# A change to a kernel

A Trainium2 kernel in raw Bass. Each change is traced through the code before it is run; then its result is given, and at the end why.

## The inputs

From the reference program:

~~~python
kernel_name = 'mk_gnn_ffn_d1_gnn_r8_3ebd99'
~~~

The reference program's inputs, by name, type and shape:

~~~text
x: float32 [6250, 256]
src: int32 [206250]
dst: int32 [206250]
edge_weight: float32 [206250]
L0_gnn_W6: float32 [256, 256]
L0_gnn_b6: float32 [256]
L0_gnn_W7: float32 [256, 256]
L0_gnn_b7: float32 [256]
L0_gnn_Wp: float32 [256, 256]
L0_gnn_bp: float32 [256]
L0_ffn_gamma: float32 [256]
L0_ffn_beta: float32 [256]
L0_ffn_Wr: float32 [256, 8]
L0_ffn_br: float32 [8]
L0_ffn_W1: float32 [8, 256, 512]
L0_ffn_b1: float32 [8, 512]
L0_ffn_W2: float32 [8, 512, 256]
L0_ffn_b2: float32 [8, 256]
~~~

## The kernel

This version passes the check below. Parts that the changes do not touch are left out, as marked.

~~~python
from contextlib import ExitStack
import concourse.bass as bass
from concourse import mybir
F32 = mybir.dt.float32
BF16 = mybir.dt.bfloat16
I32 = mybir.dt.int32
U32 = mybir.dt.uint32
ALU = mybir.AluOpType
ACT = mybir.ActivationFunctionType
AX_X = mybir.AxisListType.X
RMAX = bass.bass_isa.ReduceOp.max
P = 128
TG = 8
# ... lines 14 to 18 left out
GPI = 8
# ... lines 20 to 23 left out
PT = 2
# ... lines 25 to 27 left out
CHUNKS = 24
# ... lines 29 to 35 left out
MERGED_PAIRS = 10, 11
PAIR_SLOTS, PAIR_EVERY = 4, 3
# ... lines 38 to 44 stand in the diff
HUGE_EW = 2.0 ** 40
def ceil_div(a, b):
    return -(-a // b)
class Links:
    def __init__(self, eng, sem):
        self.eng, self.sem, self.base, self.n = eng, sem, 0, 0
    def at(self, base):
        self.base, self.n = base, 0
        return self
    def __call__(self, ins, wait=None):
        self.n += 1
        ins.then_inc(self.sem, 1)
        if wait:
            wait(self.eng, self.sem, self.base + self.n)
        else:
            self.eng.wait_ge(self.sem, self.base + self.n)
def gnn_moe_kernel(nc, A):
    x, src, dst, ew = A["x"], A["src"], A["dst"], A["edge_weight"]
    out = A["out"]
    N, D = A["n_nodes"], x.shape[1]
    E8 = src.shape[1]
    NG = A["n_groups"]
    NE = A["n_experts"]
    H = A["hidden"]
    KD = D // P
    HC = H // P
    NIT = E8 // (TG * GPI)
    FULL, REM = NG // GPI, NG % GPI
    NPAIR = ceil_div(N, PT * P)
    NB = NPAIR * PT
    XB_ALL = ceil_div(N, P)
# ... lines 76 to 84 left out
    L1_GROUPS = NG - G0
# ... lines 86 to 91 left out
    XB = NB // X_LOADS
    with ExitStack() as ctx:
        def sb(name, shape, dt=F32):
            return ctx.enter_context(nc.sbuf_tensor(name, shape, dt))
        def sem(name):
            return ctx.enter_context(nc.semaphore(name))
# ... lines 98 to 103 left out
        FILL, TRASH = NE * CAP, NE * CAP + P
        sorted_x = nc.dram_tensor("sorted_x", (TRASH + PT * P, PAY), F32, kind="Internal").ap()
        acc = nc.dram_tensor("acc", (NB * P, D), F32, kind="Internal").ap()
# ... lines 107 to 123 left out
        b6c, b7c, gac, bec = (cols[:, KD * i:KD * (i + 1)] for i in range(4))
        b1c = cols[:, 4 * KD:]
        iota_f = sb("iota_f", [P, P])
# ... lines 127 to 129 left out
        ident = sb("ident", [P, P])
        zrow = sb("zrow", [P, 2, PT, ROW])
        zr_all = sb("zr_all", [P, 2 * PT * D])
        zr = zr_all[:, :].rearrange("p (a t n) -> p a t n", a=2, t=PT)
        hT = sb("hT", [P, KD, PT * P])
        pay0 = sb("pay0", [P, PAY])
        tok_i = sb("tok_i", [P, NB], I32)
# ... lines 137 to 143 stand in the diff
        mv = sb("mv", [P, NB, 2])
        rv = sb("rv", [P, 4, NB])
# ... lines 146 to 161 left out
        OHG_W = TG * WIN // 2
# ... lines 163 to 172 left out
        o_xp = o_ohg + OHG_W
        o_a = o_xp + XP_W
        o_sc = o_a + A_W
        def area(first, words):
            return arena[:, first:first + words]
# ... lines 178 to 217 left out
        def taker(first, last):
            at = [first]
# ... lines 220 to 256 left out
        valid = l2(PT)
        trash = l2(PT)
# ... lines 259 to 264 stand in the diff
        hs = moe(2, HC, P)
        xe = moe(XB_RING, PAY)
        xeT = moe(2, KD, P)
        w_e = moe(2, 1)
        row_e = moe(XB_RING, 1).bitcast(I32)
        ye = moe(2, D)
        n_blk = moe(NE)
# ... lines 272 to 279 stand in the diff
        exp_i = moe(P).bitcast(I32)
        fill_i = moe(NE).bitcast(I32)
# ... lines 282 to 291 left out
        bank = [ctx.enter_context(nc.psum_tensor(f"bank{i}", [P, 512], F32)) for i in range(8)]
        def split(ap, a):
            return ap.rearrange("p (a n) -> p a n", a=a)
        ps_do = bank[2][:, 0:3 * NB]
        ps_xT = split(bank[4][:, :], KD)
        ps_feat = split(bank[5][:, :], PT)
        ps_b = [bank[i][:, 0:KEYS] for i in (3, 4)]
        ps_ap = bank[2][:, 0:ROW]
        ps_seg = bank[0][:, 0:ROW]
        ps_z = bank[1][0:GROWS, 0:ROW]
        ps_T = split(bank[6][:, :], KD)
# ... lines 303 to 315 stand in the diff
        zero_made, l2_consts_in = sem("zero_made"), sem("l2_consts_in")
        iota_made, dve_setup, src_made = sem("iota_made"), sem("dve_setup"), sem("src_made")
# ... lines 318 to 329 left out
        applied, zcd_ready, zd_stored, zk_in = (
            sems(n, 2) for n in ("applied", "zcd_ready", "zd_stored", "zk_in"))
        chunk_in = sems("chunk_in", 2)
        gathered = sems("gathered", RING)
        ohg_ready, s_ready, c_ready, seg_done = (sem(n) for n in ("ohg_ready", "s_ready", "c_ready", "seg_done"))
        zs_ready, z_mm, zc_ready = sem("zs_ready"), sem("z_mm"), sem("zc_ready")
        z_stored = sems("z_stored", 2)
        z_in = [sems(f"z_in{L}_", 2) for L in range(2)]
# ... lines 338 to 340 left out
        xb_in, proj_mm, ln_links, x1_ready, u_ready, z_ready, zT_mm, zT_ready = (
            sem(n) for n in ("xb_in", "proj_mm", "ln_links", "x1_ready", "u_ready", "z_ready", "zT_mm", "zT_ready"))
        lg_mm, router_links, delta_ready, tanh_ready, wf_ready, wT_mm, wT_ready = (
            sem(n) for n in ("lg_mm", "router_links", "delta_ready", "tanh_ready", "wf_ready", "wT_mm", "wT_ready"))
        b2_mm, acc_ready, acc_stored, place_links, placed, mask_links = (
            sem(n) for n in ("b2_mm", "acc_ready", "acc_stored", "place_links", "placed", "mask_links"))
        sent = sem("sent")
        w1_in, w2_in = sem("w1_in"), sem("w2_in")
        count_links, counted, pay0_made, filled = (
            sem(n) for n in ("count_links", "counted", "pay0_made", "filled"))
        xe_in = sems("xe_in", XB_RING)
        w1_made, w2_made, cols_made, b1_made = (sem(n) for n in ("w1_made", "w2_made", "cols_made", "b1_made"))
        xe_T, xe_ready, h_mm, gelu_done, y_mm, y_ready, y_added = (
            sem(n) for n in ("xe_T", "xe_ready", "h_mm", "gelu_done", "y_mm", "y_ready", "y_added"))
# ... lines 355 to 362 left out
        SETUP_DONE = 1
# ... lines 364 to 369 stand in the diff
            return ap.unsqueeze(1).broadcast_to([P, n, ap.shape[-1]])
        def bc_in(ap, n):
            return ap.unsqueeze(2).broadcast_to([P, ap.shape[-1], n])
        def tiles(ap, it, s):
            return ap[:, bass.ds(it * (GPI * TG) + s * TG, TG)]
        def pair_rows(t, b):
            return t[bass.ds(b * (PT * P), PT * P), :].rearrange("(t p) n -> p t n", p=P)
        PAIRS_FROM = STATS_FROM + X_LOADS
        ONES = 2 * (FULL - PAIRS_FROM) - NPAIR
        NORM_SLOT, XT_SLOT, PRODUCT_SLOT, FEAT_SLOT = (0, 3), (3, 6), (2, 5), (5, 7)
        assert 0 <= ONES
        def degree_iterations(eng, f, between=None):
# ... lines 382 to 389 left out
            def twos(it):
                first = it * 2 - (2 * PAIRS_FROM + ONES)
# ... lines 392 to 450 left out
        STARTS = pair_starts()
# ... lines 452 to 457 stand in the diff
            for n in range(SLOTS):
                c, j = n // 4, n % 4
                f(n, c if c < CHUNKS else None, j, n if n < L1_GROUPS else None, STAGES_AT[n])
# ... lines 461 to 463 left out
        def _(sp):
# ... lines 465 to 475 left out
            def zero_fill(L, first):
                sp.dma_start(zsum[L][first, :], zero_rows).then_inc(z_stored[L], 16)
# ... lines 478 to 481 left out
            end, bulk = E8 - 1, P - 16
# ... lines 483 to 491 left out
            for i, loads in enumerate(again):
                sp.wait_ge(f_norm, ceil_div((i + 1) * E8, PT * D))
                for t, a in loads:
                    sp.dma_start(t, a).then_inc(late_in, 16)
            for i in range(TABLE0_PARTS):
                first, last = i * XB, min((i + 1) * XB, XB_ALL)
# ... lines 498 to 500 left out
            def store_group(L, n):
# ... lines 502 to 505 left out
                sp.dma_start(zsum[L][bass.ds(base, GROWS), :], zc[:, m % 2]).then_inc(z_stored[L], 16)
            def chunk_base(c):
                return sp.value_load(bc_i[0:1, c:c + 1], min_val=0, max_val=ZROWS - 2 * P)
            def store_rows(L, c):
                base = chunk_base(c)
                sp.wait_ge(zcd_ready[L], c + 1)
                if c:
                    sp.wait_ge(zd_stored[L], 16 * c)
                sp.dma_start(zsum[L][bass.ds(base, P), :], zcd[:, c % 2]).then_inc(zd_stored[L], 16)
# ... lines 515 to 522 left out
            def load_pair(L, b, slot, turn, made):
                if made is not None:
                    sp.wait_ge(zr_made[L], made)
                sp.dma_start(zrow[:, slot], pair_rows(zsum[L], b)).then_inc(z_in[L][slot], 16)
            def load_early(b):
                if b == EARLY_PAIRS:
                    sp.wait_ge(zd_stored[0], 16 * CHUNKS)
# ... lines 530 to 532 left out
            def store_table(b):
# ... lines 534 to 536 left out
                else:
                    sp.dma_start(pair_rows(table[1], b), xp[:, bass.ds(b * PT, PT)]).then_inc(p_stored, 16)
            def load_l2_consts():
                for t, a in ((wp, A["Wp"]), (wr, A["Wr"])):
                    sp.dma_start(t, a.rearrange("(k p) n -> p k n", p=P)).then_inc(l2_consts_in, 16)
                for t, a in ((b2s, A["b2"]), (br_bc, A["br"].broadcast_to([P, NE])),
                             (bp_bc, A["bp"].broadcast_to([P, D]))):
                    sp.dma_start(t, a).then_inc(l2_consts_in, 16)
            def load_x(i, b):
                sp.wait_ge(x1_ready, i)
                sp.dma_start(xin, pair_rows(x, b)).then_inc(xb_in, 16)
# ... lines 548 to 553 stand in the diff
                for L in range(2):
                    for i in range(2):
                        zero_fill(L, bass.ds(base + i * P, P))
# ... lines 557 to 567 left out
                def merge_rows(L):
                    sp.wait_ge(zd_stored[L], 16 * (CHUNKS - 1))
                    sp.wait_ge(z_stored[L], 16 * (ZERO_FILLS[L] + LOOP_GROUPS))
                    last_base = chunk_base(CHUNKS - 1)
                    sp.dma_start(zk[:, :], zsum[L][bass.ds(last_base, P), :]).then_inc(zk_in[L], 16)
                merge_rows(0)
                load_early(0)
                for k in range(TAIL):
                    if k == TAIL_FROM:
                        store_rows(0, CHUNKS - 1)
                        sp.wait_ge(applied[0], SLICES * CHUNKS)
# ... lines 579 to 589 left out
                def layer2_slot(n, c, j, g, stages):
                    for i, b, s in stages:
# ... lines 592 to 595 left out
                        else:
                            sp.wait_ge(z_stored[1], 16 * (ZERO_FILLS[1] + min(n, L1_GROUPS)))
                            if b in MERGED_PAIRS:
                                sp.wait_ge(zd_stored[1], 16 * CHUNKS)
                        load_pair(1, b, i % 2, i // 2, i - 1 if i > 1 else None)
                        load_x(i, b)
                    if c is not None and c and j == 0:
                        store_rows(1, c - 1)
                        if c + 1 < CHUNKS:
                            load_chunk(c + 1)
                    if g is not None:
                        store_group(1, g)
# ... lines 608 to 613 stand in the diff
                layer2_slots(layer2_slot)
            with sp.Else():
                for L in range(2):
# ... lines 617 to 630 left out
                    with sp.Fori(0, NPASS) as w:
# ... lines 632 to 636 left out
                        sp.dma_start(zsum[L][bass.ds(w * WIN, WIN), :], zk[0:WIN, :]).then_inc(pass_stored, 16)
# ... lines 638 to 644 left out
                load_l2_consts()
                with sp.Fori(0, NPAIR) as b:
# ... lines 647 to 666 stand in the diff
                         acc[0:whole, :].rearrange("(a r) n -> a (r n)", a=PARTS_OUT)).then_inc(out_stored, 16)
            sp.dma_start(out[whole:N, :], acc[whole:N, :]).then_inc(out_stored, 16)
            sp.wait_ge(out_stored, 32)
        @block.gpsimd
        def _(pool):
# ... lines 672 to 677 left out
            def gathers(L, n):
                m = L * L1_GROUPS + n
                r = m % RING
                if m >= RING:
                    pool.wait_ge(seg_done, m - RING + 1)
                for j in range(TG):
                    col = (G0 + n) * TG + j
                    pool.indirect_dma_start(gat[:, r, j, :], None, table[L],
                                            bass.IndirectOffsetOnAxis(ap=src_i[:, col:col + 1], axis=0)
                                            ).then_inc(gathered[r], 16)
            def send(i, slot, q):
                wait_apart(pool, placed, i + 1)
                if q == 0 or not isinstance(i, int) or i == NPAIR - 1:
# ... lines 691 to 696 stand in the diff
                pool.wait_ge(table_in[0], 16 * TABLE0_PARTS)
# ... lines 698 to 709 stand in the diff
                    pool.wait_ge(src_in, 16)
                    def one(g):
                        wait_apart(pool, idx_in, (g + L * GALL) * 16 + 16)
                        for j in range(TG):
                            pool.indirect_dma_start(gat[:, 0, j, :], None, table[L],
                                                    bass.IndirectOffsetOnAxis(ap=idx[:, j:j + 1], axis=0)
                                                    ).then_inc(e_gathered, 16)
                    with pool.Fori(0, GALL) as g:
                        one(g)
# ... lines 719 to 731 stand in the diff
            dve.memset(zrow[:, 0, 0, :], 0.0).then_inc(zero_made, 1)
            dve.memset(zc[:], 0.0)
# ... lines 734 to 736 left out
            dve.memset(pay0[:, :], 0.0)
# ... lines 738 to 740 left out
            dve.tensor_copy(iota_f[:, :], iota_i)
            dve.tensor_copy(iota_b[:, :], iota_i)
            dve.tensor_copy(iota_key[:, 0:KEYS], key_i)
# ... lines 744 to 750 stand in the diff
            dve.tensor_copy(iota_rep, bc_in(iota_f[:, :], TI))
            dve.wait_ge(src_in, 16)
# ... lines 753 to 757 left out
            for i in range(2):
                dve.wait_ge(part_made, i + 1)
                dve.tensor_tensor(rest[i], w_sb[:, :] if i == 0 else rest[0], w3[:, i, :],
                                  ALU.subtract).then_inc(rest_made, 1)
# ... lines 762 to 941 left out
            def tile_offsets(t):
                _, values = nc.values_load_multi_w_load_instructions(
                    off_i[0:1, t:t + LOADED], [mybir.EngineType.DVE], min_val=0, max_val=P,
                    skip_runtime_bounds_check_because="off_i is clamped to 0..P where it is made")
# ... lines 946 to 1029 left out
            def mask_rows():
                link = Links(dve, mask_links)
                first = float((NPAIR - 1) * PT * P)
# ... lines 1033 to 1041 left out
            def places(i, b, slot):
                place.at(i * PLACE_STEPS)
                dve.wait_ge(wT_mm, i + 1)
                place(dve.tensor_tensor(pos, ps_rank[:, 0:PT], bc_mid(next_of[:, :], PT), ALU.add), wait_apart)
# ... lines 1046 to 1051 left out
            def first_output(i):
                dve.wait_ge(b2_mm, i + 1)
                dve.tensor_tensor(xs, x1, ps_b2, ALU.add).then_inc(acc_ready, 1)
# ... lines 1055 to 1064 left out
            def layer2_slot(n, c, j, g, stages):
                if n + 1 < L1_GROUPS:
# ... lines 1067 to 1094 stand in the diff
                dve.tensor_copy(w1_e[:, j % 2].rearrange("p k h -> p (k h)"),
                                w1_sb[:, bass.ds(e, 1)].rearrange("p a n -> p (a n)")).then_inc(w1_made, 1)
                if j > 1:
                    dve.wait_ge(gelu_done, j - 1)
                dve.tensor_copy(b1_e[:, j % 2], b1c[:, bass.ds(e * HC, HC)]).then_inc(b1_made, 1)
                if j > 1:
                    dve.wait_ge(y_mm, j - 1)
                dve.tensor_copy(w2_e[:, j % 2].rearrange("p c n -> p (c n)"),
                                w2_sb[:, bass.ds(e, 1)].rearrange("p a n -> p (a n)")).then_inc(w2_made, 1)
                dve.wait_ge(xe_in[j % XB_RING], 16 * (j // XB_RING) + 16)
                if j > 1:
                    dve.wait_ge(y_ready, j - 1)
                dve.tensor_copy(w_e[:, j % 2], xe[:, j % XB_RING, bass.ds(e + D, 1)])
# ... lines 1108 to 1123 stand in the diff
                dve.memset(wbase, -float(WIN)).then_inc(pass_moved, 1)
                def before(w):
                    wait_apart(dve, pass_moved, w + M0 + 1)
                    dve.tensor_scalar(wbase, wbase, float(WIN), None, ALU.add).then_inc(pass_moved, 1)
# ... lines 1128 to 1140 left out
                def sums(g, n):
# ... lines 1142 to 1144 left out
                    link(dve.tensor_scalar(relw, tiles_of(rel, g), wbase[:, 0:1], None, ALU.subtract), wait_apart)
                    link(dve.tensor_tensor(oh_s, bc_mid(iota_f[:, 0:WIN], TG), bc_in(relw, WIN), ALU.is_equal),
                         wait_apart)
                    link(dve.tensor_tensor(prod, oh_s, bc_mid(di_bc, TG), ALU.mult), wait_apart)
                    link(dve.tensor_reduce(col8[:, 0], prod, AX_X, ALU.add), wait_apart)
                    link(dve.tensor_tensor(col8[:, 1], col8[:, 0], gat[:, 0, :, D], ALU.mult), wait_apart)
                    dve.tensor_scalar(col8[:, 2], gat[:, 0, :, D], 0.5, None, ALU.max).then_inc(e_t, 1)
                    wait_apart(dve, e_root, n + 1)
                    link(dve.reciprocal(col8[:, 5], col8[:, 3]), wait_apart)
                    link(dve.tensor_tensor(col8[:, 5], col8[:, 5], col8[:, 4], ALU.mult), wait_apart)
                    link(dve.tensor_tensor(col8[:, 5], col8[:, 5], tiles_of(w_sb, g), ALU.mult), wait_apart)
                    dve.tensor_tensor(s_mat[:, 1], oh_s, bc_in(col8[:, 5], WIN), ALU.mult).then_inc(e_s, 1)
                def after(w):
# ... lines 1158 to 1160 left out
                    dve.memset(zk[0:WIN, D:ROW], 1.0).then_inc(pass_out, 1)
                all_passes(dve, L, (degrees, sums), before, degrees_done, after)
            bad = flag(dve)
            with dve.If(bad < 1):
# ... lines 1165 to 1180 left out
                def merge_rows(L):
                    dve.wait_ge(applied[L], SLICES * CHUNKS)
                    dve.wait_ge(zk_in[L], 16)
                    dve.wait_ge(zd_stored[L], 16 * (CHUNKS - 2))
                    dve.tensor_tensor(zcd[:, (CHUNKS - 1) % 2], ps_ap, zk[:, :], ALU.add).then_inc(zcd_ready[L], 1)
                def tail_pair(b):
                    scale_pair(0, b, b, b % 2, b // 2, b - 1 if b > 1 else None, True)
                for k in range(TAIL):
# ... lines 1189 to 1191 left out
                    if k and n < L1_GROUPS:
                        next_matrix(0, n)
                    for b in TAIL_PAIRS[k]:
                        tail_pair(b)
                for b in range(LATE_PAIR, NPAIR):
# ... lines 1197 to 1202 stand in the diff
                                  bc_in(tmin_f.rearrange("p (q t) -> p q t", t=TQ)[:, :, 0], TQ),
                                  ALU.add).then_inc(late_used, 1)
# ... lines 1205 to 1211 left out
                with dve.Fori(0, NPAIR - 1) as b:
                    for s in range(PAIR_SLOTS):
# ... lines 1214 to 1221 stand in the diff
                r, n = s % RING, it * GPI + s
                act.wait_ge(deg_free, n + 1)
                for j in range(ACT_TILES):
                    last = act.activation(oh_lo[:, r, j // TI, :, j % TI], iota_f[:, :], ACT.Square, scale=-1.0,
                                          bias=src_lo_f[:, bass.ds(it * (GPI * TG) + s * TG + j, 1)])
# ... lines 1227 to 1229 left out
                act.activation(both, both, ACT.Relu, scale=-2.0, bias=1.0).then_inc(act_lo_ready, 1)
            def feature_copies(b, stage):
# ... lines 1232 to 1235 left out
                else:
                    act.wait_ge(f_mm, b + 1)
                    nt = blocks_of(b)
                    act.copy(xp[:, bass.ds(b * PT, nt), 0:D], ps_feat[:, 0:nt]).then_inc(f_feat, 1)
            def copy_sums(L, n):
                m = L * L1_GROUPS + n
                act.wait_ge(seg_done, m + 1)
                act.copy(zs[:, :], ps_seg).then_inc(zs_ready, 1)
            def copy_rows(L, n):
# ... lines 1245 to 1247 left out
                act.copy(zc[:, m % 2], ps_z).then_inc(zc_ready, 1)
# ... lines 1249 to 1281 left out
            def pair_out(b):
                act.wait_ge(p_mm, b + 1)
                for t in range(blocks_of(b)):
                    at = bass.ds(b * PT + t, 1)
# ... lines 1286 to 1292 left out
            def features_T(i):
                act.wait_ge(zT_mm, i + 1)
                act.wait_ge(lg_mm, i)
                for k in range(KD):
                    last = act.activation(xT[:, k], ps_zT[:, k], ACT.Identity, bias=bec[:, k:k + 1],
                                          scale=gac[:, k:k + 1])
                last.then_inc(zT_ready, 1)
            def half_tanh(i):
                act.wait_ge(delta_ready, i + 1)
                act.activation(dlt[:, 1, :], dlt[:, 0, :], ACT.Tanh, scale=0.5).then_inc(tanh_ready, 1)
# ... lines 1303 to 1313 left out
            def layer2_slot(n, c, j, g, stages):
                if j == 0 and 0 < n <= 4 * (CHUNKS - 1):
# ... lines 1316 to 1325 stand in the diff
                    if s == 2:
                        half_tanh(i)
            def block_T(j):
                act.wait_ge(xe_T, j + 1)
# ... lines 1330 to 1336 stand in the diff
                act.wait_ge(h_mm, j + 1)
                act.wait_ge(b1_made, j + 1)
                if j > 1:
                    act.wait_ge(y_mm, j - 1)
                for c in range(HC):
                    last = act.activation(hs[:, j % 2, c], ps_h[j % 2][:, c], ACT.Gelu, bias=b1_e[:, j % 2, c:c + 1])
                last.then_inc(gelu_done, 1)
            def block_out(j):
                act.wait_ge(y_mm, j + 1)
# ... lines 1346 to 1352 stand in the diff
                    act.dma_start(adj[:, c].rearrange("p h w -> p (h w)"), chunks[c * P:(c + 1) * P, :]
                                  ).then_inc(chunk_in[c], 16)
            def load_experts():
                act.wait_ge(applied[1], SLICES * CHUNKS)
                load_weights()
            def load_weights():
                for e in range(NE):
                    act.dma_start(w1_sb[:, e], A["W1"][:, e * KD * H:(e + 1) * KD * H]).then_inc(w1_in, 16)
                    act.dma_start(w2_sb[:, e], A["W2"][:, e * HC * D:(e + 1) * HC * D]).then_inc(w2_in, 16)
# ... lines 1362 to 1385 left out
            with act.If(bad < 1):
# ... lines 1387 to 1403 left out
                for k in range(TAIL):
                    n = LOOP_GROUPS + k
                    copy_sums(0, n)
                    if k == TAIL_FROM:
                        act.wait_ge(applied[0], SLICES * CHUNKS)
# ... lines 1409 to 1416 left out
            with act.Else():
# ... lines 1418 to 1437 left out
                with act.Fori(0, NPAIR) as b:
                    for s in range(PAIR_SLOTS):
# ... lines 1440 to 1452 stand in the diff
            def out_degrees(it, s):
# ... lines 1454 to 1485 left out
            def apply_step(L, c, step):
                if step == 0 and c:
                    pe.wait_ge(zcd_ready[L], c)
# ... lines 1489 to 1494 left out
            def sums(L, n):
# ... lines 1496 to 1499 left out
                pe.wait_ge(zs_ready, m)
# ... lines 1501 to 1504 left out
                last.then_inc(seg_done, 1)
            def combine(L, n):
                m = L * L1_GROUPS + n
                pe.wait_ge(zs_ready, m + 1)
                pe.wait_ge(c_ready, m + 1)
                pe.wait_ge(zc_ready, m)
# ... lines 1511 to 1514 left out
            def pair_T(L, b, slot):
                pe.wait_ge(zr_made[L], b + 1)
                pe.wait_ge(h_ready[L], b)
                for t in range(PT):
                    for k in range(KD):
                        last = pe.transpose(ps_T[:, k, t * P:(t + 1) * P], zr[:, slot, t, k * P:(k + 1) * P],
                                            ident[:, :])
                last.then_inc(T_mm[L], 1)
            def project(b, L, weights, to):
                pe.wait_ge(h_ready[L], b + 1)
# ... lines 1525 to 1531 stand in the diff
                                         stop=(k == KD - 1))
# ... lines 1533 to 1553 left out
            def ranks(i, slot):
# ... lines 1555 to 1561 left out
                for t in range(PT):
                    last = pe.transpose(ps_wT[:, t], zx[:, slot, t, D:D + NE], ident[:, :])
# ... lines 1564 to 1570 stand in the diff
            def stage_first(i, slot, s):
                if s == 0:
                    pair_T(1, i, slot)
                if s == 2:
                    normed_T(i, slot)
                if s == 3:
                    ranks(i, slot)
            def stage_last(i, s):
                if s == 0:
                    project(i, 1, wp, ps_proj)
                if s == 2:
                    logits(i)
# ... lines 1583 to 1588 stand in the diff
                if j == 0 and c is not None:
# ... lines 1590 to 1592 left out
                for i, _, s in stages[:1]:
                    stage_first(i, i % 2, s)
                if g is not None:
# ... lines 1596 to 1598 left out
                for i, _, s in stages[:1]:
                    stage_last(i, s)
# ... lines 1601 to 1612 stand in the diff
                pe.wait_ge(xe_ready, j + 1)
                if j > 1:
                    pe.wait_ge(gelu_done, j - 1)
                for c in range(HC):
                    for k in range(KD):
                        last = pe.matmul(ps_h[j % 2][:, c], w1_e[:, j % 2, k, c * P:(c + 1) * P], xeT[:, j % 2, k],
                                         start=(k == 0), stop=(k == KD - 1))
                last.then_inc(h_mm, 1)
# ... lines 1621 to 1631 stand in the diff
            zeros = zrow[:, 0, 0, 0:3 * NB]
            pe.matmul(ps_do, ident[:, :], zeros, start=True, stop=False).then_inc(deg_free, RING)
# ... lines 1634 to 1644 left out
            pe.matmul(ps_do, ident[:, :], zeros, start=False, stop=True).then_inc(do_closed, 1)
# ... lines 1646 to 1677 left out
            with pe.Else():
# ... lines 1679 to 1704 left out
                pe.wait_ge(l2_consts_in, 16 * N_L2)
                with pe.Fori(0, NPAIR) as b:
# ... lines 1707 to 1719 stand in the diff
    import concourse.bacc as bacc
# ... lines 1721 to 1724 left out
    ne, _, h = a["L0_ffn_W1"].shape
# ... lines 1726 to 1753 left out
    aps.update(n_nodes=n, n_groups=n_groups, n_experts=ne, hidden=h)
# ... lines 1755 to 1757 left out
~~~

## The check

Each version is built for the chip and then run in the instruction-level simulator with its race detector on. The run must end, and the outputs must be finite and agree with the reference within bounds. A version can fail by a data race, a semaphore race, a deadlock, NaN or inf, wrong values, a read of memory that it has not written, or a refusal by the build. The simulator fills memory that was never written with NaN and refuses most reads of bytes that still belong to an earlier tile.

## Change 1, to the kernel above

~~~diff
--- before.py
+++ after.py
@@ -38,7 +38,7 @@
 CAP = 6400
 PAY = 265
 XB_RING = 3
-BLOCKS = 105
+BLOCKS, LATE_PAIRS, PER_SLOT, FILL_FROM = 105, 2, 2, 40
 SEND_LAG = 5
 PARTS_OUT = 16
 TINY_EW = 2.0 ** -15
@@ -137,7 +137,6 @@
         tok = sb("tok", [P, NB])
         tri = sb("tri", [P, P], BF16)
         ones_b = sb("ones_b", [P, P], BF16)
-        first_of = sb("first_of", [P, NE])
         next_of = sb("next_of", [P, NE])
         st6 = sb("st6", [P, XB, 6])
         mv_load = sb("mv_load", [P, XB, 2])
@@ -259,6 +258,7 @@
         moe = taker(o_xp, o_sc)
         w1_sb = moe(NE, KD * H)
         w2_sb = moe(NE, HC * D)
+        o_w1e = o_xp + NE * (KD * H + HC * D)
         w1_e = moe(2, KD, H)
         w2_e = moe(2, HC, D)
         b1_e = moe(2, HC)
@@ -272,8 +272,8 @@
         n_blk_i = moe(NE).bitcast(I32)
         ends = moe(NE)
         jump = moe(NE)
-        passed, jumps = (w1_e[:, i].rearrange("p k h -> p (k h)").rearrange("p (e j) -> p e j", e=NE)
-                         for i in range(2))
+        taken = moe(NE)
+        list_from = moe(NE + 1)
         first_f = moe(P)
         exp_f = moe(P)
         first_i = moe(P).bitcast(I32)
@@ -303,13 +303,13 @@
         ps_f = split(bank[7][:, :], PT)
         ps_proj = split(bank[3][:, :], PT)
         ps_zT = split(bank[4][:, :], KD)
-        ps_b2 = split(bank[5][:, :], PT)
+        ps_b2 = split(bank[3][:, :], PT)
         ps_lg = split(bank[7][:, 0:PT * NE], PT)
         ps_wT = split(bank[7][0:NE, P:(1 + PT) * P], PT)
         ps_rank = split(bank[4][:, 0:(PT + 1) * NE], PT + 1)
-        ps_xe = [split(bank[6 + i][:, 0:KD * P], KD) for i in range(2)]
-        ps_h = [split(bank[2 + i][:, :], HC) for i in range(2)]
-        ps_y = [bank[4 + i][:, 0:D] for i in range(2)]
+        ps_xe = split(bank[0][:, 0:KD * P], KD)
+        ps_h = [split(bank[i][:, :], HC) for i in (2, 5)]
+        ps_y = bank[1][:, 0:D]
         ps_win = bank[5][:, 0:WIN]
         ps_pass = bank[0][0:WIN, 0:ROW]
         src_in, w_in, x_in, consts_in, late_in = (sem(n) for n in ("src_in", "w_in", "x_in", "consts_in", "late_in"))
@@ -364,6 +364,7 @@
         TAIL_FILLS = 3
         ZERO_FILLS = (TAIL_FILLS + 2, TAIL_FILLS + 2)
         LOADED = 10
+        WHOLE_STEPS = 24
         TABLE0_PARTS = X_LOADS
         block = ctx.enter_context(nc.Block())
         def bc_mid(ap, n):
@@ -452,6 +453,13 @@
         SLOTS = STARTS[-1][0] + PAIR_SLOTS
         STAGES_AT = [[(i, b, n - slot) for i, (slot, b) in enumerate(STARTS) if 0 <= n - slot < PAIR_SLOTS]
                      for n in range(SLOTS)]
+        WHOLE = ceil_div((NPAIR - LATE_PAIRS) * PT * P * 2 - NE * (P - 1), P)
+        FRONT = PER_SLOT * (SLOTS - L1_GROUPS)
+        LISTED_AT = STARTS[NPAIR - LATE_PAIRS - 1][0] + PAIR_SLOTS - 1
+        assert STARTS[-1][1] == NPAIR - 1 and LISTED_AT + 2 * SEND_LAG - PAIR_SLOTS - 2 < L1_GROUPS + 1
+        assert 4 * CHUNKS < LISTED_AT and FRONT + XB_RING < FILL_FROM and FILL_FROM + NE < WHOLE
+        def blocks_at(n):
+            return range(PER_SLOT * (n - L1_GROUPS), PER_SLOT * (n - L1_GROUPS + 1)) if n >= L1_GROUPS else range(0)
         SENDS_AT = [[(i, n - slot - SEND_LAG) for i, (slot, b) in enumerate(STARTS) if n - slot - SEND_LAG in (0, 1)]
                     for n in range(SLOTS + SEND_LAG)]
         def layer2_slots(f):
@@ -548,6 +556,17 @@
             def store_acc(i, b):
                 sp.wait_ge(acc_ready, i + 1)
                 sp.dma_start(pair_rows(acc, b), xs).then_inc(acc_stored, 16)
+            def load_block(j):
+                first = sp.value_load(first_i[0:1, j:j + 1], min_val=0, max_val=FILL)
+                if j >= XB_RING:
+                    sp.wait_ge(xe_T, j - XB_RING + 1)
+                    sp.wait_ge(cols_made, j - XB_RING + 1)
+                sp.dma_start(xe[:, j % XB_RING], sorted_x[bass.ds(first, P), :]).then_inc(xe_in[j % XB_RING], 16)
+            def first_blocks():
+                sp.wait_ge(counted, 1)
+                sp.wait_ge(sent, 16 * 2 * PT * (NPAIR - LATE_PAIRS))
+                for j in range(XB_RING):
+                    load_block(j)
             bad = flag(sp)
             with sp.If(bad < 1):
                 base = chunk_base(CHUNKS - 1)
@@ -608,6 +627,10 @@
                     if n == 4 * CHUNKS - 1:
                         merge_rows(1)
                         store_rows(1, CHUNKS - 1)
+                    if n == L1_GROUPS:
+                        first_blocks()
+                    for j in blocks_at(n):
+                        load_block(j + XB_RING)
                     for i, b, s in stages:
                         if s == PAIR_SLOTS - 1:
                             store_acc(i, b)
@@ -647,20 +670,21 @@
                     load_pair(1, b, 0, b, b)
                     load_x(b, b)
                     store_acc(b, b)
-            sp.wait_ge(sent, 16 * 2 * PT * NPAIR)
-            sp.wait_ge(pay0_made, 1)
-            sp.dma_start(sorted_x[FILL:FILL + P, :], pay0[:, :]).then_inc(filled, 16)
-            sp.wait_ge(counted, 1)
-            for e in range(NE):
-                end = sp.value_load(fill_i[0:1, e:e + 1], min_val=0, max_val=FILL)
-                sp.dma_start(sorted_x[bass.ds(end, P), :], pay0[:, :]).then_inc(filled, 16)
-            sp.wait_ge(filled, 16 * (1 + NE))
-            for j in range(BLOCKS):
-                first = sp.value_load(first_i[0:1, j:j + 1], min_val=0, max_val=FILL)
-                if j >= XB_RING:
-                    sp.wait_ge(xe_T, j - XB_RING + 1)
-                    sp.wait_ge(cols_made, j - XB_RING + 1)
-                sp.dma_start(xe[:, j % XB_RING], sorted_x[bass.ds(first, P), :]).then_inc(xe_in[j % XB_RING], 16)
+                first_blocks()
+                for j in range(FRONT):
+                    load_block(j + XB_RING)
+            for j in range(FRONT + XB_RING, BLOCKS):
+                if j == FILL_FROM:
+                    sp.wait_ge(sent, 16 * 2 * PT * NPAIR)
+                    sp.wait_ge(pay0_made, 1)
+                    sp.wait_ge(counted, 2)
+                    sp.dma_start(sorted_x[FILL:FILL + P, :], pay0[:, :]).then_inc(filled, 16)
+                if FILL_FROM <= j < FILL_FROM + NE:
+                    end = sp.value_load(fill_i[0:1, j - FILL_FROM:j - FILL_FROM + 1], min_val=0, max_val=FILL)
+                    sp.dma_start(sorted_x[bass.ds(end, P), :], pay0[:, :]).then_inc(filled, 16)
+                if j == WHOLE:
+                    sp.wait_ge(filled, 16 * (1 + NE))
+                load_block(j)
             sp.wait_ge(y_added, 16 * BLOCKS)
             whole = N // PARTS_OUT * PARTS_OUT
             sp.dma_start(out[0:whole, :].rearrange("(a r) n -> a (r n)", a=PARTS_OUT),
@@ -691,6 +715,14 @@
                     wait_apart(pool, sent, (i * (2 * PT) + q) * 16)
                 pool.indirect_dma_start(sorted_x, bass.IndirectOffsetOnAxis(
                     ap=idx_i[:, slot, q // 2, q % 2:q % 2 + 1], axis=0), zx[:, slot, q // 2, :], None).then_inc(sent, 16)
+            def add_block(j):
+                if j in (0, WHOLE):
+                    pool.wait_ge(acc_stored, 16 * (NPAIR if j else NPAIR - LATE_PAIRS))
+                pool.wait_ge(y_ready, j + 1)
+                if j:
+                    pool.wait_ge(y_added, 16 * j)
+                pool.indirect_dma_start(acc, bass.IndirectOffsetOnAxis(ap=row_e[:, j % XB_RING], axis=0),
+                                        ye[:, j % 2], None, compute_op=ALU.add).then_inc(y_added, 16)
             bad = flag(pool)
             with pool.If(bad < 1):
                 pool.wait_ge(src_in, 16)
@@ -698,12 +730,18 @@
                 for n in range(L1_GROUPS):
                     gathers(0, n)
                 pool.wait_ge(p_stored, 16 * NPAIR)
-                for n in range(SLOTS + SEND_LAG):
-                    if n < L1_GROUPS:
-                        gathers(1, n)
+                for n in range(L1_GROUPS):
+                    gathers(1, n)
                     for i, half in SENDS_AT[n]:
                         for q in range(half * PT, half * PT + PT):
                             send(i, i % 2, q)
+                for n in range(L1_GROUPS, SLOTS):
+                    for j in blocks_at(n):
+                        add_block(j)
+                    for i, _, s in STAGES_AT[n]:
+                        if s == PAIR_SLOTS - 1:
+                            for q in range(2 * PT):
+                                send(i, i % 2, q)
             with pool.Else():
                 for L in range(2):
                     pool.wait_ge(do_in_table, 16 * (L + 1))
@@ -719,13 +757,10 @@
                 with pool.Fori(0, NPAIR) as b:
                     for q in range(2 * PT):
                         send(b, 0, q)
-            pool.wait_ge(acc_stored, 16 * NPAIR)
-            for j in range(BLOCKS):
-                pool.wait_ge(y_ready, j + 1)
-                if j:
-                    pool.wait_ge(y_added, 16 * j)
-                pool.indirect_dma_start(acc, bass.IndirectOffsetOnAxis(ap=row_e[:, j % XB_RING], axis=0),
-                                        ye[:, j % 2], None, compute_op=ALU.add).then_inc(y_added, 16)
+                for j in range(FRONT):
+                    add_block(j)
+            for j in range(FRONT, BLOCKS):
+                add_block(j)
         @block.vector
         def _(dve):
             step = Links(dve, dve_setup)
@@ -744,7 +779,6 @@
             step(dve.tensor_copy(row_f[:, :], row_i))
             dve.tensor_copy(tok[:, :], tok_i[:, :])
             dve.tensor_scalar(next_of[:, :], iota_f[:, 0:NE], float(CAP), None, ALU.mult)
-            dve.tensor_scalar(first_of[:, :], iota_f[:, 0:NE], float(CAP), None, ALU.mult)
             dve.tensor_scalar(tri[:, :], iota_f[:, :], row_f[:, 0:1], None, ALU.is_gt)
             dve.tensor_scalar(pay0[:, PAY - 1:PAY], row_f[:, :], float(N), None, ALU.add).then_inc(pay0_made, 1)
             step(dve.tensor_scalar(ident[:, :], iota_f[:, :], row_f[:, 0:1], None, ALU.is_equal))
@@ -1067,28 +1101,55 @@
                     next_matrix(1, n + 1)
                 if n == 4 * CHUNKS:
                     merge_rows(1)
+                if n == L1_GROUPS:
+                    weights_ready()
+                if n >= L1_GROUPS:
+                    experts(blocks_at(n))
                 for i, b, s in stages:
                     pair_stage(i, b, s, i % 2, i // 2, i - 1 if i > 1 else None)
-            def block_table():
-                link = Links(dve, count_links)
-                dve.tensor_copy(fill_i, next_of[:, :])
-                link(dve.tensor_tensor(n_blk, next_of[:, :], first_of[:, :], ALU.subtract))
-                link(dve.tensor_scalar(n_blk, n_blk, float(P - 1), None, ALU.add))
+                if n == LISTED_AT:
+                    list_whole()
+            def block_table(first, n, scratch, link):
+                whole = first == 0
+                passed, jumps = (area(scratch[i], NE * n).rearrange("p (e j) -> p e j", e=NE) for i in range(2))
+                at = iota_f[:, 0:n]
+                if whole:
+                    link(dve.tensor_scalar(list_from, iota_f[:, 0:NE + 1], float(CAP), None, ALU.mult))
+                else:
+                    dve.tensor_copy(fill_i, next_of[:, :])
+                link(dve.tensor_tensor(n_blk, next_of[:, :], list_from[:, 0:NE], ALU.subtract))
+                if not whole:
+                    link(dve.tensor_scalar(n_blk, n_blk, float(P - 1), None, ALU.add))
                 link(dve.tensor_copy(n_blk_i, n_blk))
                 link(dve.tensor_single_scalar(n_blk_i, n_blk_i, 7, op=ALU.logical_shift_right))
                 link(dve.tensor_copy(n_blk, n_blk_i))
-                dve.tensor_scalar(jump, n_blk, float(-P), float(CAP), ALU.mult, ALU.add)
+                link(dve.scalar_tensor_tensor(out=jump, in0=n_blk, scalar=-float(P), in1=list_from[:, 0:NE],
+                                              op0=ALU.mult, op1=ALU.subtract))
+                dve.tensor_tensor(jump, jump, list_from[:, 1:NE + 1], ALU.add)
                 link(dve.tensor_copy(ends, n_blk))
                 for e in range(1, NE):
                     link(dve.tensor_tensor(ends[:, e:e + 1], ends[:, e - 1:e], n_blk[:, e:e + 1], ALU.add))
-                link(dve.tensor_tensor(passed, bc_mid(iota_f[:, :], NE), bc_in(ends, P), ALU.is_ge))
-                link(dve.tensor_tensor(jumps, passed, bc_in(jump, P), ALU.mult))
-                link(dve.tensor_reduce(exp_f, passed.rearrange("p e j -> p j e"), AX_X, ALU.add))
-                link(dve.tensor_reduce(first_f, jumps.rearrange("p e j -> p j e"), AX_X, ALU.add))
-                link(dve.scalar_tensor_tensor(out=first_f, in0=iota_f[:, :], scalar=float(P), in1=first_f, op0=ALU.mult,
-                                              op1=ALU.add))
-                dve.tensor_scalar(exp_i, exp_f, float(NE - 1), None, ALU.min)
-                dve.tensor_scalar(first_i, first_f, float(FILL), None, ALU.min).then_inc(counted, 1)
+                link(dve.tensor_tensor(passed, bc_mid(at, NE), bc_in(ends, n), ALU.is_ge))
+                link(dve.tensor_tensor(jumps, passed, bc_in(jump, n), ALU.mult))
+                link(dve.tensor_reduce(exp_f[:, 0:n], passed.rearrange("p e j -> p j e"), AX_X, ALU.add))
+                link(dve.tensor_reduce(first_f[:, 0:n], jumps.rearrange("p e j -> p j e"), AX_X, ALU.add))
+                link(dve.scalar_tensor_tensor(out=first_f[:, 0:n], in0=at, scalar=float(P), in1=first_f[:, 0:n],
+                                              op0=ALU.mult, op1=ALU.add))
+                link(dve.tensor_scalar(first_f[:, 0:n], first_f[:, 0:n], list_from[:, 0:1], None, ALU.add))
+                dve.tensor_scalar(exp_i[:, first:first + n], exp_f[:, 0:n], float(NE - 1), None, ALU.min)
+                dve.tensor_scalar(first_i[:, first:first + n], first_f[:, 0:n], float(FILL), None, ALU.min
+                                  ).then_inc(counted, 1)
+                if whole:
+                    link(dve.scalar_tensor_tensor(out=taken, in0=ends, scalar=-1.0, in1=n_blk, op0=ALU.mult, op1=ALU.add))
+                    link(dve.tensor_scalar(taken, taken, float(n), 0.0, ALU.add, ALU.max))
+                    link(dve.tensor_tensor(taken, taken, n_blk, ALU.min))
+                    link(dve.scalar_tensor_tensor(out=list_from[:, 0:NE], in0=taken, scalar=float(P),
+                                                  in1=list_from[:, 0:NE], op0=ALU.mult, op1=ALU.add))
+                    assert link.n == WHOLE_STEPS, link.n
+            def list_whole():
+                block_table(0, WHOLE, (o_w1e, o_w1e + NE * P), Links(dve, count_links))
+            def list_rest():
+                block_table(WHOLE, BLOCKS - WHOLE, (0, NE * P), Links(dve, count_links).at(WHOLE_STEPS))
             def block_weights(j, e):
                 if j > 1:
                     dve.wait_ge(h_mm, j - 1)
@@ -1108,16 +1169,20 @@
                 if j >= XB_RING:
                     dve.wait_ge(y_added, 16 * (j - XB_RING + 1))
                 dve.tensor_copy(row_e[:, j % XB_RING], xe[:, j % XB_RING, PAY - 1:PAY]).then_inc(cols_made, 1)
-            def experts():
+            def experts_of(blocks):
+                _, of = nc.values_load_multi_w_load_instructions(
+                    exp_i[0:1, blocks[0]:blocks[-1] + 1], [mybir.EngineType.DVE], min_val=0, max_val=NE - 1,
+                    skip_runtime_bounds_check_because="exp_i is clamped to 0..7 where it is made")
+                return of
+            def weights_ready():
                 dve.wait_ge(counted, 1)
                 dve.wait_ge(w1_in, 16 * NE)
                 dve.wait_ge(w2_in, 16 * NE)
-                for j in range(BLOCKS):
-                    if j % LOADED == 0:
-                        _, of = nc.values_load_multi_w_load_instructions(
-                            exp_i[0:1, j:min(j + LOADED, BLOCKS)], [mybir.EngineType.DVE], min_val=0, max_val=NE - 1,
-                            skip_runtime_bounds_check_because="exp_i is clamped to 0..7 where it is made")
-                    block_weights(j, of[j % LOADED])
+            def experts(blocks):
+                for j in blocks:
+                    if (j - blocks[0]) % LOADED == 0:
+                        of = experts_of(blocks[j - blocks[0]:][:LOADED])
+                    block_weights(j, of[(j - blocks[0]) % LOADED])
             def slow_layer(L):
                 first, link, E_STEPS = Links(dve, slow_first), Links(dve, slow_links), 8
                 W0, M0 = L * NPASS, L * (NPASS + 1)
@@ -1197,6 +1262,7 @@
                     tail_pair(b)
                 next_matrix(1, 0)
                 layer2_slots(layer2_slot)
+                dve.wait_ge(seg_done, 2 * L1_GROUPS)
             with dve.Else():
                 dve.tensor_tensor(rel[:, :].rearrange("p (q t) -> p q t", t=TQ),
                                   rel[:, :].rearrange("p (q t) -> p q t", t=TQ),
@@ -1214,8 +1280,12 @@
                         pair_stage(b, b, s, 0, b, b)
                 for s in range(PAIR_SLOTS):
                     pair_stage(NPAIR - 1, NPAIR - 1, s, 0, NPAIR - 1, NPAIR - 1)
-            block_table()
-            experts()
+                list_whole()
+                weights_ready()
+                experts(range(FRONT))
+            list_rest()
+            dve.wait_ge(counted, 2)
+            experts(range(FRONT, BLOCKS))
         @block.scalar
         def _(act):
             def act_one_hots(it, s):
@@ -1316,10 +1386,17 @@
                     copy_chunk(1, n // 4 - 1)
                 if n == 4 * CHUNKS:
                     load_experts()
+                js = blocks_at(n)
+                if n == L1_GROUPS:
+                    block_T(0)
+                if js:
+                    block_step(js[0])
                 if g is not None:
                     copy_sums(1, g)
                 for i, _, s in stages:
                     stage_of(i, s)
+                for j in js[1:]:
+                    block_step(j)
                 if g is not None:
                     copy_rows(1, g)
                 for i, _, s in stages:
@@ -1330,7 +1407,7 @@
                 if j > 1:
                     act.wait_ge(h_mm, j - 1)
                 for k in range(KD):
-                    last = act.activation(xeT[:, j % 2, k], ps_xe[j % 2][:, k], ACT.Identity, bias=bec[:, k:k + 1],
+                    last = act.activation(xeT[:, j % 2, k], ps_xe[:, k], ACT.Identity, bias=bec[:, k:k + 1],
                                           scale=gac[:, k:k + 1])
                 last.then_inc(xe_ready, 1)
             def block_gelu(j):
@@ -1346,7 +1423,13 @@
                 act.wait_ge(cols_made, j + 1)
                 if j > 1:
                     act.wait_ge(y_added, 16 * (j - 1))
-                act.activation(ye[:, j % 2], ps_y[j % 2], ACT.Copy, scale=w_e[:, j % 2]).then_inc(y_ready, 1)
+                act.activation(ye[:, j % 2], ps_y, ACT.Copy, scale=w_e[:, j % 2]).then_inc(y_ready, 1)
+            def block_step(j):
+                if j + 1 < BLOCKS:
+                    block_T(j + 1)
+                block_gelu(j)
+                if j:
+                    block_out(j - 1)
             def load_chunks():
                 act.wait_ge(chunk_stored, 16 * CHUNKS)
                 for c in range(2):
@@ -1440,13 +1523,11 @@
                         stage_of(b, s)
                         if s == 2:
                             half_tanh(b)
-            block_T(0)
-            for j in range(BLOCKS):
-                if j + 1 < BLOCKS:
-                    block_T(j + 1)
-                block_gelu(j)
-                if j:
-                    block_out(j - 1)
+                block_T(0)
+                for j in range(FRONT):
+                    block_step(j)
+            for j in range(FRONT, BLOCKS):
+                block_step(j)
             block_out(BLOCKS - 1)
         @block.tensor
         def _(pe):
@@ -1525,7 +1606,7 @@
                 if L == 0:
                     pe.wait_ge(p_out, b)
                 else:
-                    pe.wait_ge(x1_ready, b)
+                    pe.wait_ge(acc_ready, b)
                 for t in range(PT):
                     for k in range(KD):
                         last = pe.matmul(to[:, t], hT[:, k, t * P:(t + 1) * P], weights[:, k], start=(k == 0),
@@ -1564,7 +1645,7 @@
                 last.then_inc(wT_mm, 1)
             def second_bias(i):
                 pe.wait_ge(wT_ready, i + 1)
-                pe.wait_ge(acc_ready, i)
+                pe.wait_ge(x1_ready, i + 1)
                 for t in range(PT):
                     last = pe.matmul(ps_b2[:, t], wT[:, t], b2s, start=True, stop=True)
                 last.then_inc(b2_mm, 1)
@@ -1583,6 +1664,8 @@
                 if s == 3:
                     second_bias(i)
             def layer2_slot(n, c, j, g, stages):
+                if n >= L1_GROUPS:
+                    return tail_slot(n, stages)
                 steps = range(SLOT_STEPS[j], SLOT_STEPS[j + 1]) if c is not None else range(0)
                 if g is not None:
                     sums(1, g)
@@ -1601,12 +1684,28 @@
                 for i, _, s in stages[1:]:
                     stage_first(i, i % 2, s)
                     stage_last(i, s)
+            def tail_slot(n, stages):
+                first, second = blocks_at(n)
+                if n == L1_GROUPS:
+                    pe.wait_ge(zs_ready, 2 * L1_GROUPS)
+                    pe.wait_ge(zc_ready, 2 * L1_GROUPS)
+                    pe.wait_ge(zcd_ready[1], CHUNKS)
+                    block_T(0)
+                block_step(first)
+                for i, _, s in stages[:-1]:
+                    stage_first(i, i % 2, s)
+                    stage_last(i, s)
+                for i, _, s in stages[-1:]:
+                    stage_first(i, i % 2, s)
+                block_step(second)
+                for i, _, s in stages[-1:]:
+                    stage_last(i, s)
             def block_T(j):
                 pe.wait_ge(xe_in[j % XB_RING], 16 * (j // XB_RING) + 16)
-                if j > 1:
-                    pe.wait_ge(xe_ready, j - 1)
+                if j:
+                    pe.wait_ge(xe_ready, j)
                 for k in range(KD):
-                    last = pe.transpose(ps_xe[j % 2][:, k], xe[:, j % XB_RING, k * P:(k + 1) * P], ident[:, :])
+                    last = pe.transpose(ps_xe[:, k], xe[:, j % XB_RING, k * P:(k + 1) * P], ident[:, :])
                 last.then_inc(xe_T, 1)
             def block_up(j):
                 pe.wait_ge(w1_made, j + 1)
@@ -1621,11 +1720,17 @@
             def block_down(j):
                 pe.wait_ge(w2_made, j + 1)
                 pe.wait_ge(gelu_done, j + 1)
-                if j > 1:
-                    pe.wait_ge(y_ready, j - 1)
+                if j:
+                    pe.wait_ge(y_ready, j)
                 for c in range(HC):
-                    last = pe.matmul(ps_y[j % 2], hs[:, j % 2, c], w2_e[:, j % 2, c], start=(c == 0), stop=(c == HC - 1))
+                    last = pe.matmul(ps_y, hs[:, j % 2, c], w2_e[:, j % 2, c], start=(c == 0), stop=(c == HC - 1))
                 last.then_inc(y_mm, 1)
+            def block_step(j):
+                if j + 1 < BLOCKS:
+                    block_T(j + 1)
+                block_up(j)
+                if j:
+                    block_down(j - 1)
             pe.wait_ge(consts_in, 16 * N_CONSTS)
             pe.wait_ge(dve_setup, 2)
             pe.wait_ge(zero_made, 1)
@@ -1707,13 +1812,11 @@
                     for s in range(PAIR_SLOTS):
                         stage_first(b, 0, s)
                         stage_last(b, s)
-            block_T(0)
-            for j in range(BLOCKS):
-                if j + 1 < BLOCKS:
-                    block_T(j + 1)
-                block_up(j)
-                if j:
-                    block_down(j - 1)
+                block_T(0)
+                for j in range(FRONT):
+                    block_step(j)
+            for j in range(FRONT, BLOCKS):
+                block_step(j)
             block_down(BLOCKS - 1)
 def kernel(**inputs):
     import numpy as np
~~~

### Trace

1. The hunks in order.
- Constants `LATE_PAIRS, PER_SLOT, FILL_FROM` = 2, 2, 40; `first_of` goes; `o_w1e`, `taken`, `list_from` are new.
- PSUM: `ps_b2` to bank 3, one `ps_xe` in bank 0, `ps_h` in banks 2 and 5, one `ps_y` in bank 1.
- `WHOLE_STEPS`, `WHOLE`, `FRONT`, `LISTED_AT`, two asserts, `blocks_at`.
- SP: `load_block`, `first_blocks` inside both branches; fills move to `j >= FILL_FROM`.
- Pool: `add_block`; tail sends move to stage 3.
- DVE: `block_table` split into `list_whole` and `list_rest`; `weights_ready`, `experts(blocks)`; a wait on `seg_done`.
- ACT and PE: `block_step` interleaved with tail pair stages; new waits in `project`, `second_bias`, `block_T`, `block_down`, `tail_slot`.

2. Link count for `whole`: `list_from` 1, `n_blk` subtract 1, three conversions 3, `jump` 1, `ends` copy 1, the scan 7 (NE = 8), `passed`, `jumps`, two reduces, the `first_f` fma and the add 6, the `taken` block 4. The total is 24, equal to `WHOLE_STEPS`, so the assert holds and `list_rest` starts its waits at 25.

3. Unlinked DVE neighbours. `dve.tensor_tensor(jump, jump, list_from[:, 1:NE + 1], ALU.add)` follows a linked write of `jump`. Its reader `jumps` comes nine links later, behind waits on later instructions of the same queue, the shape the old `jump` write had. After `exp_i` and `first_i` read `exp_f`, `first_f`, the next writes of those are in `list_rest`, after many links. `list_from[:, 0:NE]` is updated under a link before `list_rest` reads it. `list_from[NE]` = 8·6400 = 51200 = `FILL` is written once by the first link.

4. `o_w1e`: `w1_sb` and `w2_sb` take NE·(KD·H + HC·D) words from `o_xp`, so it is the start of `w1_e`. With KD = 2 and H = 512 (`ps_h` is HC = 4 by 128), `w1_e` holds 2048 words; `passed` takes 8·WHOLE words at 0 and `jumps` at 1024, both inside while WHOLE < 128. The first weight copy into `w1_e` follows `weights_ready`, `dve.wait_ge(counted, 1)`, and the reduces reading scratch are linked. Is that area still `xp` or `adj` at `LISTED_AT`? The assert `4 * CHUNKS < LISTED_AT` puts it after `merge_rows(1)`, whose `dve.wait_ge(applied[L], SLICES * CHUNKS)` is the same guard the weight loads use.

5. `list_rest` uses `area(0, …)` and `area(1024, …)`. The layout of the arena start is left out. The new `dve.wait_ge(seg_done, 2 * L1_GROUPS)` orders these writes after the last segment matmul, which covers gather and one-hot buffers read by those matmuls. Whether a pair-stage buffer lives there cannot be seen; the `l2` taker's bounds are also left out.

6. Does `list_whole` list only rows already written? `LISTED_AT` is the stage-3 slot of pair index NPAIR−3, and the call follows the stage loop, so `next_of` counts NPAIR−2 pairs. `first_blocks` waits `sent >= 16·4·(NPAIR−2)`. WHOLE = ceil((tokens·2 − 8·127)/128) is a lower bound on the sum of floors, since `STARTS[-1][1] == NPAIR - 1` keeps the partial pair late. BLOCKS = 105 fits N = 6250: NPAIR 25, WHOLE = ceil((11776 − 1016)/128) = 85, above FILL_FROM + NE = 48. `taken` = min(max(85 − (ends − n_blk), 0), n_blk) moves `list_from` past exactly the listed blocks.

7. `sent` is shared by in-flight sends. `send` waits `sent >= (4i+q)·16` at q = 0, so pair NPAIR−2 sends only after the threshold of step 6 is met; no later increment fills that count. Late sends write rows at or past the old `next_of`, disjoint from whole blocks. Fills at `fill_i` follow `sent` for all pairs and `counted` 2, start at the final `next_of`, and lie past every whole block. Blocks from 85 wait `filled >= 144`.

8. Are any sends dropped? The old loop ran `SENDS_AT` to SLOTS+4; now only n < L1_GROUPS. A pair with start+3 ≥ L1_GROUPS is sent in the tail, and start+5 > L1_GROUPS so not twice. A pair with start+3 < L1_GROUPS needs start+6 < L1_GROUPS. For pair NPAIR−3, start = LISTED_AT − 3, and the assert reads LISTED_AT + 4 < L1_GROUPS + 1, so start+6 ≤ L1_GROUPS. Equality would put the second half at n = L1_GROUPS, outside the loop; the assert leaves that one case open, and `pair_starts` is left out, so the actual gap is unknown. A loss there would hang SP on `sent`. Pair NPAIR−2 must have start+3 ≥ L1_GROUPS, likewise unseen.

9. `acc`: `add_block(0)` waits `acc_stored >= 16·(NPAIR−2)`. `first_output` for later pairs cannot be shown to wait on stores, yet `xs` is single, and the printed `second_bias` lost `acc_ready`. Whole blocks hold only tokens of early pairs, so their accumulates miss the late pairs' rows; j = 85 waits for all NPAIR stores. Accumulates are chained by `y_added >= 16·j`, which the Trainium skill's page "DMA: Bandwidth & Descriptors" requires for accumulating DMAs on shared rows.

10. Bank 3 holds `ps_proj` and `ps_b2`. `project(b)` waits `acc_ready >= b`, so `first_output(b−1)` has read `ps_b2`. `second_bias(i)` waits `x1_ready >= i+1`, so `ps_proj` is read. Can these cycle? With starts 3 apart, stage 3 of i and stage 0 of i+1 share a slot; PE runs `stages[:1]` (older) first, and `tail_slot` runs `stages[:-1]` first, so `second_bias(i)` precedes `project(i+1)`. DVE's stage loop has the same order.

11. Banks 0, 1, 2: `tail_slot` waits `zs_ready` and `zc_ready` at 2·L1_GROUPS and `zcd_ready[1] >= 24` before `block_T(0)`, clearing `ps_seg`, `ps_z`, `ps_ap`. Bank 5 no longer serves pairs. Single buffers: `block_T(j)` waits `xe_ready >= j`, `block_down(j)` waits `y_ready >= j`. ACT order T(0), T(1), gelu(0), T(2), gelu(1), out(0) against PE T(0), T(1), up(0), T(2), up(1), down(0): each wait is met by an earlier item.

12. Lookahead cycles. Slot with blocks j, j+1: DVE `block_weights(j+1)` waits `y_mm >= j`, needing down(j−1), in PE's first step of the slot, before pair stages; `y_ready >= j` needs out(j−1), ACT's first step; `y_added` for j−2 comes from Pool's previous slot. Pool's tail order is add(j), add(j+1), sends. add(j+1) needs out(j+1), in ACT's step j+2 of the next slot, which needs DVE weights j+2, needing add(j−1) only. For j+3: `y_added >= 16·(j+1)`, add(j), met. The sends delayed behind add(j+1) block SP only at j = 40, beyond FRONT+3. SP `load_block(j+4)` waits `cols_made >= j+2` and `xe_T >= j+2`, both this slot's, then `store_acc`. After the branch, `list_rest` needs no block.

13. No fault is shown. The open points, ranked: a lost send at the edge of step 8 (hang), then `area(0)` overlap in step 5 (race). The riskiest new access is the tail write to banks 0–2, closed by the three waits at `n == L1_GROUPS` in `tail_slot`. The forecast is a pass, with moderate confidence.

Verdict before the run: it passes the check (chance of passing: 57 in 100).

### Result

The version passed the check. It also gave the right result on a Trainium2 chip.

## Why change 1 passed

A near version failed with a data race:

~~~text
PsumBankConflict: PSUM bank conflict (core 0): PE WRITE(bank0) and the earlier Activation READ(bank0) both use PSUM bank 0, partitions 0-31, and nothing orders them: the earlier instruction is Activation instruction #2976 and engine PE is only synchronized with Activation instructions through #2974.
Prior Instruction I-42028 : ACT Activation out=[dt.float32@arena_set+32327:[[39315, 128], [1, 128]]] in=[dt.float32@bank0_set+128:[[512, 128], [1, 128]], dt.float32@cols_set+7:[[40, 128], [1, 1]], dt.float32@cols_set+5:[[40, 128], [1, 1]], 0] func=ActivationFunctionType.Identity  update:S[xe_ready]++1
[cut]
~~~

From that version to this one:

~~~diff
--- before.py
+++ after.py
@@ -308,7 +308,7 @@
         ps_wT = split(bank[7][0:NE, P:(1 + PT) * P], PT)
         ps_rank = split(bank[4][:, 0:(PT + 1) * NE], PT + 1)
-        ps_xe = [split(bank[0][:, i * KD * P:(i + 1) * KD * P], KD) for i in range(2)]
+        ps_xe = split(bank[0][:, 0:KD * P], KD)
         ps_h = [split(bank[i][:, :], HC) for i in (2, 5)]
-        ps_y = [bank[1][:, i * D:(i + 1) * D] for i in range(2)]
+        ps_y = bank[1][:, 0:D]
         ps_win = bank[5][:, 0:WIN]
         ps_pass = bank[0][0:WIN, 0:ROW]
@@ -1408,5 +1408,5 @@
                     act.wait_ge(h_mm, j - 1)
                 for k in range(KD):
-                    last = act.activation(xeT[:, j % 2, k], ps_xe[j % 2][:, k], ACT.Identity, bias=bec[:, k:k + 1],
+                    last = act.activation(xeT[:, j % 2, k], ps_xe[:, k], ACT.Identity, bias=bec[:, k:k + 1],
                                           scale=gac[:, k:k + 1])
                 last.then_inc(xe_ready, 1)
@@ -1424,5 +1424,5 @@
                 if j > 1:
                     act.wait_ge(y_added, 16 * (j - 1))
-                act.activation(ye[:, j % 2], ps_y[j % 2], ACT.Copy, scale=w_e[:, j % 2]).then_inc(y_ready, 1)
+                act.activation(ye[:, j % 2], ps_y, ACT.Copy, scale=w_e[:, j % 2]).then_inc(y_ready, 1)
             def block_step(j):
                 if j + 1 < BLOCKS:
@@ -1703,8 +1703,8 @@
             def block_T(j):
                 pe.wait_ge(xe_in[j % XB_RING], 16 * (j // XB_RING) + 16)
-                if j > 1:
-                    pe.wait_ge(xe_ready, j - 1)
+                if j:
+                    pe.wait_ge(xe_ready, j)
                 for k in range(KD):
-                    last = pe.transpose(ps_xe[j % 2][:, k], xe[:, j % XB_RING, k * P:(k + 1) * P], ident[:, :])
+                    last = pe.transpose(ps_xe[:, k], xe[:, j % XB_RING, k * P:(k + 1) * P], ident[:, :])
                 last.then_inc(xe_T, 1)
             def block_up(j):
@@ -1721,8 +1721,8 @@
                 pe.wait_ge(w2_made, j + 1)
                 pe.wait_ge(gelu_done, j + 1)
-                if j > 1:
-                    pe.wait_ge(y_ready, j - 1)
+                if j:
+                    pe.wait_ge(y_ready, j)
                 for c in range(HC):
-                    last = pe.matmul(ps_y[j % 2], hs[:, j % 2, c], w2_e[:, j % 2, c], start=(c == 0), stop=(c == HC - 1))
+                    last = pe.matmul(ps_y, hs[:, j % 2, c], w2_e[:, j % 2, c], start=(c == 0), stop=(c == HC - 1))
                 last.then_inc(y_mm, 1)
             def block_step(j):
~~~

The change packs the expert blocks' PSUM into banks 0, 1, 2 and 5 while pair stages still run. The weakest place is bank 0 (`ps_xe`) and bank 1 (`ps_y`), each written by PE and read by ACT.

The deciding rule comes from the Trainium skill's page "PSUM — Partial Sum Buffer": two engines may not touch one bank and quadrant at once, even at different columns, so the guard goes by bank.

The near version split bank 0 into two column halves, `bank[0][:, i * KD * P:(i + 1) * KD * P]`, and kept `pe.wait_ge(xe_ready, j - 1)` under `if j > 1`. PE's transposes for block j were then ordered only after ACT's reads of block j−2. The message names the read that was left unordered: I-42028, the activation on `bank0_set+128` that carries `xe_ready`, Activation instruction #2976, with PE synchronized only through #2974. The writer's line is cut from the message, but PE issues its `ps_seg` and `ps_pass` writes before `block_T(0)`, so the only later PE writer of bank 0 is `block_T` of the next block.

This version waits `pe.wait_ge(xe_ready, j)`. The increment sits on the last of the KD activations, so all reads of block j−1 finish before bank 0 is written. `pe.wait_ge(y_ready, j)` does the same for bank 1; no message shows that conflict (not run). The original kernel had the same `j - 1` waits, safe there because each parity had its own bank (`bank[6 + i]`, `bank[4 + i]`).

The trace in hindsight. Step 8 is false at its edge case: with start = LISTED_AT − 3, the assert LISTED_AT + 4 < L1_GROUPS + 1 gives start+7 ≤ L1_GROUPS, so start+6 < L1_GROUPS and the equality it called open is excluded. Only its doubt about pair NPAIR−2 stood, and step 13 ranked the excluded edge as the first risk. Step 11 decided it by quoting `xe_ready >= j` and `y_ready >= j`, but it did not state the bank rule. Step 13 named the three entry waits of `tail_slot` as the riskiest place, while the near version broke at the per-block wait in `block_T`.

The 24 links of step 2 and WHOLE = 85 recount correctly. Step 6 used N = 6250, the row count of `x`, and step 4 inferred KD = 2 and H = 512. Steps 5 and 9 and the last sentence of step 8 rested on left-out lines. The run ended without a race, which settles the lost send of step 8, the `area(0)` overlap of step 5 and the `xs` doubt of step 9 for this input.

To carry over. When a double-buffered PSUM tensor is moved into one bank, check that the PE write of block j waits for the other engine's last read of block j−1. Two column halves of one bank do not allow the looser wait of two separate banks.
